# A change to a kernel

A Trainium2 kernel in Tile for eight cores. Each change is traced through the code before it is run; then its result is given, and at the end why.

## The inputs

From the reference program:

~~~python
kernel_name = 'mk_seq_postln_d1_jaxref_r8_d7400a'
~~~

The reference program's inputs, by name, type and shape, before any split over the cores:

~~~text
L0_attn_x: bfloat16 [4, 512, 128]
L0_attn_qkv_w: bfloat16 [384, 128]
L0_attn_qkv_b: bfloat16 [384]
L0_attn_fc_w: bfloat16 [128, 128]
L0_attn_fc_b: bfloat16 [128]
L0_ffn_w1_w: bfloat16 [512, 128]
L0_ffn_w1_s: bfloat16 [512]
L0_ffn_w2_w: bfloat16 [512, 128]
L0_ffn_w2_s: bfloat16 [512]
L0_ffn_h1_w: bfloat16 [512, 512]
L0_ffn_h1_s: bfloat16 [512]
L0_ffn_h2_w: bfloat16 [512, 512]
L0_ffn_h2_s: bfloat16 [512]
L0_ffn_w3_w: bfloat16 [128, 512]
L0_ffn_w3_s: bfloat16 [128]
~~~

## The kernel

This version passes the check below. Lines that stand in the diff are not repeated here, as marked.

~~~python
import math
import concourse.bass as bass
import concourse.tile as tile
from concourse import mybir
from concourse.libnrt import ArmIdentity
from concourse.kernels.custom_comms.operand import get_peer_info
AF = mybir.ActivationFunctionType
OP = mybir.AluOpType
AX = mybir.AxisListType
ENG = mybir.EngineType
F32 = mybir.dt.float32
BF = mybir.dt.bfloat16
SCALE = 8 ** -0.5
EPS = 1e-5
SHIFT = 70.0
ARMS = 128
def input_shard_spec():
    return {"L0_attn_x": (("core_a", "core_b"), None, None)}
def _rank_addr(arm, r):
    want = arm.logical - arm.logical % 8 + r
    for k in range(ARMS):
        a = ArmIdentity(k, n=ARMS)
        if a.logical == want and a.pa.rid == arm.pa.rid:
            return a.pa
    raise ValueError(want)
def kernel(tc, ins, outs):
    nc = tc.nc
# ... lines 28 to 370 stand in the diff
~~~

## The check

Each version is built for the chip and then run in the instruction-level simulator with its race detector on. The run must end, and the outputs must be finite and agree with the reference within bounds. A version can fail by a data race, a semaphore race, a deadlock, NaN or inf, wrong values, a read of memory that it has not written, or a refusal by the build. The simulator fills memory that was never written with NaN and refuses most reads of bytes that still belong to an earlier tile. Tile gives a tile its slot at its first write; tiles of one tag take their slots in the order in which the code first writes them, while other ready work may be reordered; a deadlock over slots is found when the kernel is built.

## Change 1, to the kernel above

~~~diff
--- before.py
+++ after.py
@@ -28,343 +28,419 @@
     out = outs[0]
     with tc.sbuf_pool(name="cst", bufs=1) as cst, tc.sbuf_pool(name="wrk", bufs=2) as wrk, \
             tc.psum_pool(name="ps", bufs=2) as ps, tc.sbuf_pool(name="pp", bufs=3) as pp:
-        every = cst.tile([128, 8, 2, 128], BF, name="every")
-        mine = [cst.tile([128, 128], BF, name=f"mine{t}") for t in range(2)]
-        nc.vector.memset(every[:], 0.0)
-        with tc.collective(replica_groups=[list(range(8))], shared_outs=[every[:]], sems=2) as cc:
-            with tc.manual_schedule(engines={ENG.PE, ENG.Activation}):
-                _body(tc, nc, ins, cst, wrk, ps, pp, every, mine, cc)
-        outv = out[:, :, :].flatten_outer_dims() if hasattr(out, "flatten_outer_dims") else None
+        order = {ENG.PE, ENG.Activation, ENG.DVE, ENG.Pool, ENG.SP}
+        k = _Kernel(tc, nc, ins, cst, wrk, ps, pp)
+        with tc.manual_schedule(engines=order):
+            k.start()
+        with tc.collective(replica_groups=[list(range(8))], shared_outs=[k.every[:]], sems=2) as cc:
+            k.cc = cc
+            with tc.manual_schedule(engines=order):
+                k.main()
         o2 = out[:, :, :].rearrange("b (r p t) e -> p (b r) t e", r=2, p=128)
-        nc.sync.dma_start(out=o2, in_=every[:])
-def _body(tc, nc, ins, cst, wrk, ps, pp, every, mine, cc):
-    x = ins["L0_attn_x"]
-    def ld(eng, shape, name, src):
-        t = cst.tile(shape, BF, name=name)
+        nc.sync.dma_start(out=o2, in_=k.every[:])
+class _Kernel:
+    def __init__(self, tc, nc, ins, cst, wrk, ps, pp):
+        self.tc, self.nc, self.ins, self.cst, self.wrk, self.ps, self.pp = tc, nc, ins, cst, wrk, ps, pp
+    def c(self, shape, name, dt=BF):
+        return self.cst.tile(shape, dt, name=name)
+    def ld(self, eng, shape, name, src):
+        t = self.c(shape, name)
         eng.dma_start(out=t[:], in_=src)
         return t
-    xk = ld(nc.sync, [128, 2, 2, 128], "xk", x[0, :, :].rearrange("(h p t) d -> p h t d", h=2, p=128))
-    wn = ld(nc.scalar, [128, 3, 128], "wn", ins["L0_attn_qkv_w"][:, :].rearrange("(c p) d -> p c d", p=128))
-    brow0 = ld(nc.sync, [1, 384], "brow0", ins["L0_attn_qkv_b"].rearrange("(o e) -> o e", o=1))
-    vb = cst.tile([128, 1], BF, name="vb")
-    nc.sync.dma_start(out=vb[:], in_=ins["L0_attn_qkv_b"].rearrange("(h s j) -> h j s", s=3, j=8)[:, :, 2])
-    fcw = ld(nc.sync, [128, 128], "fcw", ins["L0_attn_fc_w"][:, :])
-    col = lambda n: ins[n].rearrange("(p o) -> p o", p=128)
-    fcb = ld(nc.sync, [128, 1], "fcb", col("L0_attn_fc_b"))
-    wv4 = lambda n: ins[n][:, :].rearrange("(p c) d -> p c d", c=4)
-    w1n = ld(nc.sync, [128, 4, 128], "w1n", wv4("L0_ffn_w1_w"))
-    s1 = ld(nc.sync, [128, 4], "s1", col("L0_ffn_w1_s"))
-    w2n = ld(nc.sync, [128, 4, 128], "w2n", wv4("L0_ffn_w2_w"))
-    s2 = ld(nc.sync, [128, 4], "s2", col("L0_ffn_w2_s"))
-    h1n = ld(nc.sync, [128, 4, 512], "h1n", wv4("L0_ffn_h1_w"))
-    sh1 = ld(nc.sync, [128, 4], "sh1", col("L0_ffn_h1_s"))
-    h2n = ld(nc.sync, [128, 4, 512], "h2n", wv4("L0_ffn_h2_w"))
-    sh2 = ld(nc.sync, [128, 4], "sh2", col("L0_ffn_h2_s"))
-    w3n = ld(nc.sync, [128, 512], "w3n", ins["L0_ffn_w3_w"][:, :])
-    s3 = ld(nc.sync, [128, 1], "s3", col("L0_ffn_w3_s"))
-    nc.scalar.preload_act_table_set("natural_log_exp_and_others")
-    g = nc.gpsimd
-    ident = cst.tile([128, 128], BF, name="ident")
-    g.memset(ident[:], 0.0)
-    g.affine_select(out=ident[:], in_=ident[:], compare_op=OP.not_equal, fill=1.0, base=0,
-                    pattern=[[-1, 128]], channel_multiplier=1)
-    hm = cst.tile([128, 4, 2], F32, name="hm")
-    g.memset(hm[:], 1.0)
-    g.affine_select(out=hm[:], in_=hm[:], compare_op=OP.is_ge, fill=0.0, base=0,
-                    pattern=[[-32, 4], [-8, 2]], channel_multiplier=1)
-    g.affine_select(out=hm[:], in_=hm[:], compare_op=OP.is_ge, fill=0.0, base=7,
-                    pattern=[[32, 4], [8, 2]], channel_multiplier=-1)
-    spr = cst.tile([128, 4, 2], F32, name="spr")
-    g.memset(spr[:], 0.0)
-    g.affine_select(out=spr[:], in_=spr[:], compare_op=OP.not_equal, fill=1.0, base=-16,
-                    pattern=[[-32, 4], [-1, 2]], channel_multiplier=1)
-    wTp = cst.tile([128, 2, 8, 32], BF, name="wTp")
-    g.memset(wTp[:], 0.0)
-    bpad = cst.tile([1, 2, 8, 32], BF, name="bpad")
-    g.memset(bpad[:], 0.0)
-    g.memset(bpad[:, 1, :, 16:18], -1.0)
-    one1 = cst.tile([1, 512], BF, name="one1")
-    g.memset(one1[:], 1.0)
-    selN = cst.tile([128, 4, 32], BF, name="selN")
-    g.memset(selN[:], 0.0)
-    g.tensor_copy(selN[:, :, 16:18], hm[:])
-    tiny = cst.tile([128, 1], F32, name="tiny")
-    g.memset(tiny[:], 1e-30)
-    for i in range(2):
-        g.tensor_copy(bpad[:, i, :, 0:16].rearrange("o h (a j) -> o h a j", a=2),
-                      brow0[:].rearrange("o (h a s j) -> o s h a j", a=2, s=3, j=8)[:, i])
-    vaug = cst.tile([128, 4, 16, 9], BF, name="vaug")
-    g.memset(vaug[:, :, :, 8:9], 1.0)
-    eps = cst.tile([128, 1], F32, name="eps")
-    g.memset(eps[:], EPS)
-    nhalf = cst.tile([128, 1], F32, name="nhalf")
-    g.memset(nhalf[:], -0.5)
-    onesd = cst.tile([128, 128], BF, name="onesd")
-    g.memset(onesd[:], 1.0 / 128)
-    cen = cst.tile([128, 128], BF, name="cen")
-    g.tensor_scalar(cen[:], ident[:], 1.0 / 128, None, op0=OP.subtract)
-    cen2 = cst.tile([128, 128], BF, name="cen2")
-    g.tensor_scalar(cen2[:], cen[:], 2.0, None, op0=OP.mult)
-    msk = cst.tile([128, 2], F32, name="msk")
-    nc.vector.tensor_reduce(out=msk[:], in_=hm[:].rearrange("p g j -> p j g"), axis=AX.X, op=OP.add)
-    nc.vector.tensor_scalar(msk[:], msk[:], SCALE, None, op0=OP.mult)
-    m1 = cst.tile([128, 2], F32, name="m1")
-    nc.vector.tensor_reduce(out=m1[:], in_=spr[:].rearrange("p g j -> p j g"), axis=AX.X, op=OP.add)
-    off = cst.tile([128, 2], F32, name="off")
-    nc.vector.tensor_scalar(off[:], m1[:], -SHIFT, None, op0=OP.mult)
-    rb = cst.tile([128, 1], F32, name="rb")
-    nc.vector.tensor_scalar(rb[:], m1[:, 0:1], m1[:, 1:2], 1.0, op0=OP.add, op1=OP.subtract)
-    nc.vector.tensor_scalar(rb[:], rb[:], 200.0, math.log(SCALE), op0=OP.mult, op1=OP.add)
-    hb = nc.tensor.partition_id() % 2
-    xp = ps.tile([128, 512], BF, name="xp", tag="m")
-    for i in range(4):
-        nc.tensor.transpose(xp[:, i * 128:(i + 1) * 128], xk[:, i // 2, i % 2, :], ident[:])
-    xT = cst.tile([128, 512], BF, name="xT")
-    nc.vector.tensor_copy(xT[:], xp[:])
-    wp = ps.tile([128, 384], BF, name="wp", tag="m")
-    for i in range(3):
-        nc.tensor.transpose(wp[:, i * 128:(i + 1) * 128], wn[:, i, :], ident[:])
-    wpv = wp[:].rearrange("d (h a s j) -> d s h a j", a=2, s=3, j=8)
-    nc.vector.tensor_copy(wTp[:, 1, :, 0:16].rearrange("d h (a j) -> d h a j", a=2), wpv[:, 1])
-    nc.scalar.copy(wTp[:, 0, :, 0:16].rearrange("d h (a j) -> d h a j", a=2), wpv[:, 0])
-    wTv = cst.tile([128, 128], BF, name="wTv")
-    nc.scalar.copy(wTv[:].rearrange("d (h j) -> d h j", j=8), wp[:].rearrange("d (h s j) -> d s h j", s=3, j=8)[:, 2])
-    kT = [cst.tile([128, 512], BF, name=f"kT{i}") for i in range(2)]
-    qm0 = cst.tile([128, 2, 2, 2, 128], BF, name="qm0")
-    qm = [cst.tile([128, 2, 2, 128], BF, name=f"qmf{i}") for i in range(2)]
-    kq = [ps.tile([128, 2, 512], F32, name=f"kq{i}", tag="s") for i in range(2)]
-    for i in range(2):
-        nc.tensor.matmul(kq[i][:, 0], lhsT=bpad[:, 1, 4 * i:4 * i + 4].rearrange("o g r -> o (g r)"), rhs=one1[:], start=True, stop=False)
-        nc.tensor.matmul(kq[i][:, 1, 0:256], lhsT=bpad[:, 0, 4 * i:4 * i + 4].rearrange("o g r -> o (g r)"), rhs=one1[:, 0:256], start=True, stop=False)
-    for i in range(2):
-        nc.tensor.matmul(kq[i][:, 0], lhsT=wTp[:, 1, 4 * i:4 * i + 4].rearrange("d g r -> d (g r)"), rhs=xT[:], start=False, stop=True)
-        nc.tensor.matmul(kq[i][:, 1, 0:256], lhsT=wTp[:, 0, 4 * i:4 * i + 4].rearrange("d g r -> d (g r)"),
-                         rhs=xT[:, bass.ds(hb * 256, 256)], start=False, stop=True)
-        ksq = wrk.tile([128, 512], BF, name=f"ksq{i}", tag="ksq")
-        nc.scalar.activation(ksq[:], kq[i][:, 0], AF.Square)
-        qsq = wrk.tile([128, 256], BF, name=f"qsq{i}", tag="qsq")
-        nc.scalar.activation(qsq[:], kq[i][:, 1, 0:256], AF.Square)
-        kn = ps.tile([128, 512], F32, name=f"kn{i}", tag="m")
-        nc.tensor.matmul(kn[:], lhsT=selN[:].rearrange("p g r -> p (g r)"), rhs=ksq[:], start=True, stop=True)
-        qn = ps.tile([128, 256], F32, name=f"qn{i}", tag="m")
-        nc.tensor.matmul(qn[:], lhsT=selN[:].rearrange("p g r -> p (g r)"), rhs=qsq[:], start=True, stop=True)
-        nc.vector.tensor_copy(kT[i][:], kq[i][:, 0])
-        k2 = wrk.tile([128, 1], F32, name=f"k2{i}", tag="k2")
-        nc.vector.tensor_reduce(out=k2[:], in_=kn[:], axis=AX.X, op=OP.max)
-        for j in range(2):
-            nc.vector.tensor_scalar(qm0[:, i, :, j], kq[i][:, 1, 0:256].rearrange("p (t q) -> p t q", t=2),
-                                    msk[:, j:j + 1], off[:, j:j + 1], op0=OP.mult, op1=OP.add)
-        lq = wrk.tile([128, 256], F32, name=f"lq{i}", tag="lq")
-        nc.scalar.activation(lq[:], qn[:], AF.Ln, bias=tiny[:], scale=k2[:])
-        ct = wrk.tile([128, 2, 128], BF, name=f"ct{i}", tag="ct")
-        nc.scalar.activation(ct[:].rearrange("p t q -> p (t q)"), lq[:], AF.Exp, bias=rb[:], scale=0.5)
-        for j in range(2):
-            nc.vector.scalar_tensor_tensor(out=qm[i][:, :, j], in0=ct[:], scalar=m1[:, j:j + 1], in1=qm0[:, i, :, j],
-                                           op0=OP.mult, op1=OP.add)
-        if i == 0:
-            vp = ps.tile([128, 4, 16, 8], F32, name="vp", tag="y", bufs=1)
-            for kt in range(4):
-                nc.tensor.matmul(vp[:, kt], lhsT=xT[:, kt * 128:(kt + 1) * 128], rhs=wTv[:], start=True, stop=True)
-            nc.vector.tensor_copy(vaug[:, :, :, 0:8], vp[:])
+    def start(self):
+        nc, ins, g, v = self.nc, self.ins, self.nc.gpsimd, self.nc.vector
+        self.hb = nc.tensor.partition_id() % 2
+        x = ins["L0_attn_x"]
+        self.xk = self.ld(nc.sync, [128, 2, 2, 128], "xk", x[0, :, :].rearrange("(h p t) d -> p h t d", h=2, p=128))
+        self.wn = self.ld(nc.scalar, [128, 3, 128], "wn", ins["L0_attn_qkv_w"][:, :].rearrange("(c p) d -> p c d", p=128))
+        nc.scalar.preload_act_table_set("natural_log_exp_and_others")
+        col = lambda n: ins[n].rearrange("(p o) -> p o", p=128)
+        wv4 = lambda n: ins[n][:, :].rearrange("(p c) d -> p c d", c=4)
+        self.brow0 = self.ld(nc.sync, [1, 384], "brow0", ins["L0_attn_qkv_b"].rearrange("(o e) -> o e", o=1))
+        self.vb = self.c([128, 1], "vb")
+        nc.sync.dma_start(out=self.vb[:], in_=ins["L0_attn_qkv_b"].rearrange("(h s j) -> h j s", s=3, j=8)[:, :, 2])
+        self.fcw = self.ld(nc.sync, [128, 128], "fcw", ins["L0_attn_fc_w"][:, :])
+        self.fcb = self.ld(nc.sync, [128, 1], "fcb", col("L0_attn_fc_b"))
+        self.wsrc, self.ssrc = {}, {}
+        for n, full in (("1", "w1"), ("2", "w2"), ("h1", "h1"), ("h2", "h2")):
+            wide = 512 if n[0] == "h" else 128
+            self.ssrc[n] = self.ld(nc.sync, [128, 4], "s" + n, col(f"L0_ffn_{full}_s"))
+            self.wsrc[n] = self.ld(nc.sync, [128, 4, wide], "n" + n, wv4(f"L0_ffn_{full}_w"))
+        self.ssrc["3"] = self.ld(nc.sync, [128, 1], "s3", col("L0_ffn_w3_s"))
+        self.wsrc["3"] = self.ld(nc.sync, [128, 512], "n3", ins["L0_ffn_w3_w"][:, :])
+        self.zz = self.c([128, 512], "zz")
+        v.memset(self.zz[:], 0.0)
+        self.wTp = self.c([128, 2, 8, 32], "wTp")
+        v.memset(self.wTp[:], 0.0)
+        self.bpad = self.c([1, 2, 8, 32], "bpad")
+        v.memset(self.bpad[:], 0.0)
+        v.memset(self.bpad[:, 1, :, 16:18], -1.0)
+        self.one1 = self.c([1, 128], "one1")
+        v.memset(self.one1[:], 1.0)
+        self.every = self.c([128, 8, 2, 128], "every")
+        v.memset(self.every[:], 0.0)
+        self.mine = [self.c([128, 128], f"mine{t}") for t in range(2)]
+        self.ident = ident = self.c([128, 128], "ident")
+        g.memset(ident[:], 0.0)
+        hm = self.c([128, 4, 2], "hm", F32)
+        g.memset(hm[:], 1.0)
+        spr = self.c([128, 4, 2], "spr", F32)
+        g.memset(spr[:], 0.0)
+        self.selN = self.c([128, 4, 32], "selN")
+        g.memset(self.selN[:], 0.0)
+        g.affine_select(out=ident[:], in_=ident[:], compare_op=OP.not_equal, fill=1.0, base=0,
+                        pattern=[[-1, 128]], channel_multiplier=1)
+        g.affine_select(out=hm[:], in_=hm[:], compare_op=OP.is_ge, fill=0.0, base=0,
+                        pattern=[[-32, 4], [-8, 2]], channel_multiplier=1)
+        g.affine_select(out=hm[:], in_=hm[:], compare_op=OP.is_ge, fill=0.0, base=7,
+                        pattern=[[32, 4], [8, 2]], channel_multiplier=-1)
+        g.affine_select(out=spr[:], in_=spr[:], compare_op=OP.not_equal, fill=1.0, base=-16,
+                        pattern=[[-32, 4], [-1, 2]], channel_multiplier=1)
+        g.tensor_copy(self.selN[:, :, 16:18], hm[:])
+        self.tiny = self.c([128, 1], "tiny", F32)
+        g.memset(self.tiny[:], 1e-30)
+        self.eps = self.c([128, 1], "eps", F32)
+        g.memset(self.eps[:], EPS)
+        self.nhalf = self.c([128, 1], "nhalf", F32)
+        g.memset(self.nhalf[:], -0.5)
+        self.vaug = self.c([128, 4, 16, 9], "vaug")
+        g.memset(self.vaug[:, :, :, 8:9], 1.0)
+        self.onesd = self.c([128, 128], "onesd")
+        g.memset(self.onesd[:], 1.0 / 128)
+        self.msk = self.c([128, 2], "msk", F32)
+        v.tensor_reduce(out=self.msk[:], in_=hm[:].rearrange("p g j -> p j g"), axis=AX.X, op=OP.add)
+        v.tensor_scalar(self.msk[:], self.msk[:], SCALE, None, op0=OP.mult)
+        self.m1 = m1 = self.c([128, 2], "m1", F32)
+        v.tensor_reduce(out=m1[:], in_=spr[:].rearrange("p g j -> p j g"), axis=AX.X, op=OP.add)
+        self.rb = rb = self.c([128, 1], "rb", F32)
+        v.tensor_scalar(rb[:], m1[:, 0:1], m1[:, 1:2], 1.0, op0=OP.add, op1=OP.subtract)
+        v.tensor_scalar(rb[:], rb[:], 200.0, math.log(SCALE), op0=OP.mult, op1=OP.add)
+        self.off = self.c([128, 2], "off", F32)
+        v.tensor_scalar(self.off[:], m1[:], -SHIFT, None, op0=OP.mult)
+    def dummy(self, out, n=512):
+        self.nc.tensor.matmul(out, lhsT=self.zz[:, 0:128], rhs=self.zz[:, 0:n], start=True, stop=True)
+    def main(self):
+        nc, ps, wrk, v, a, pe = self.nc, self.ps, self.wrk, self.nc.vector, self.nc.scalar, self.nc.tensor
+        ident, wTp, vaug = self.ident, self.wTp, self.vaug
+        dm = ps.tile([128, 512], F32, name="dm", tag="y", bufs=1)
+        for _ in range(5):
+            self.dummy(dm[:])
+        xp = ps.tile([128, 512], BF, name="xp", tag="m")
+        for i in range(4):
+            pe.transpose(xp[:, i * 128:(i + 1) * 128], self.xk[:, i // 2, i % 2, :], ident[:])
+        self.xT = xT = self.c([128, 512], "xT")
+        v.tensor_copy(xT[:], xp[:])
+        wp = ps.tile([128, 384], BF, name="wp", tag="m")
+        for i in range(3):
+            pe.transpose(wp[:, i * 128:(i + 1) * 128], self.wn[:, i, :], ident[:])
+        wpv = wp[:].rearrange("d (h a s j) -> d s h a j", a=2, s=3, j=8)
+        v.tensor_copy(wTp[:, 1, :, 0:16].rearrange("d h (a j) -> d h a j", a=2), wpv[:, 1])
+        a.copy(wTp[:, 0, :, 0:16].rearrange("d h (a j) -> d h a j", a=2), wpv[:, 0])
+        for i in range(2):
+            v.tensor_copy(self.bpad[:, i, :, 0:16].rearrange("o h (a j) -> o h a j", a=2),
+                          self.brow0[:].rearrange("o (h a s j) -> o s h a j", a=2, s=3, j=8)[:, i])
+        bc = ps.tile([128, 2, 2], F32, name="bc", tag="o", bufs=1)
+        for i in range(2):
+            for s in range(2):
+                pe.matmul(bc[:, i, s:s + 1], lhsT=self.bpad[:, i, 4 * s:4 * s + 4].rearrange("o g r -> o (g r)"),
+                          rhs=self.one1[:, 0:1], start=True, stop=True)
+        bcol = self.c([128, 2, 2], "bcol", F32)
+        v.tensor_copy(bcol[:], bc[:])
+        offs = self.c([128, 2, 2], "offs", F32)
+        for s in range(2):
+            v.scalar_tensor_tensor(out=offs[:, s], in0=self.msk[:], scalar=bcol[:, 0, s:s + 1], in1=self.off[:],
+                                   op0=OP.mult, op1=OP.add)
+        wTv = self.c([128, 128], "wTv")
+        a.copy(wTv[:].rearrange("d (h j) -> d h j", j=8), wp[:].rearrange("d (h s j) -> d s h j", s=3, j=8)[:, 2])
+        kT = self.kT = [self.c([128, 512], f"kT{i}") for i in range(2)]
+        qm0 = [[self.c([128, 2, 128], f"qz{i}{t}") for t in range(2)] for i in range(2)]
+        qm = self.qm = [[self.c([128, 2, 128], f"qm{i}{t}") for t in range(2)] for i in range(2)]
+        selN = self.selN[:].rearrange("p g r -> p (g r)")
+        kq = [ps.tile([128, 2, 512], F32, name=f"kq{i}", tag="s") for i in range(2)]
+        def proj(i):
+            pe.matmul(kq[i][:, 0], lhsT=wTp[:, 1, 4 * i:4 * i + 4].rearrange("d g r -> d (g r)"), rhs=xT[:], start=True, stop=True)
+            pe.matmul(kq[i][:, 1, 0:256], lhsT=wTp[:, 0, 4 * i:4 * i + 4].rearrange("d g r -> d (g r)"),
+                      rhs=xT[:, bass.ds(self.hb * 256, 256)], start=True, stop=True)
+        def qz(i, t):
+            for j in range(2):
+                v.tensor_scalar(qm0[i][t][:, j], kq[i][:, 1, t * 128:(t + 1) * 128],
+                                self.msk[:, j:j + 1], offs[:, i, j:j + 1], op0=OP.mult, op1=OP.add)
+        def qfin(i, t, ct):
+            for j in range(2):
+                v.scalar_tensor_tensor(out=qm[i][t][:, j], in0=ct, scalar=self.m1[:, j:j + 1], in1=qm0[i][t][:, j],
+                                       op0=OP.mult, op1=OP.add)
+        qsq = [self.c([128, 256], f"qsq{i}") for i in range(2)]
+        ksq = [self.c([128, 512], f"ksq{i}") for i in range(2)]
+        k2 = [self.c([128, 1], f"k2{i}", F32) for i in range(2)]
+        proj(0)
+        a.activation(ksq[0][:], kq[0][:, 0], AF.Square, bias=bcol[:, 1, 0:1])
+        a.activation(qsq[0][:], kq[0][:, 1, 0:256], AF.Square, bias=bcol[:, 0, 0:1])
+        proj(1)
+        qz(0, 0)
+        v.tensor_scalar(kT[0][:], kq[0][:, 0], bcol[:, 1, 0:1], None, op0=OP.add)
+        kn = ps.tile([128, 512], F32, name="kn0", tag="m")
+        pe.matmul(kn[:], lhsT=selN, rhs=ksq[0][:], start=True, stop=True)
+        qn0 = ps.tile([128, 256], F32, name="qn0", tag="m")
+        pe.matmul(qn0[:], lhsT=selN, rhs=qsq[0][:], start=True, stop=True)
+        v.tensor_reduce(out=k2[0][:], in_=kn[:], axis=AX.X, op=OP.max)
+        vp = ps.tile([128, 4, 16, 8], F32, name="vp", tag="y", bufs=1)
+        for kt in range(4):
+            pe.matmul(vp[:, kt], lhsT=xT[:, kt * 128:(kt + 1) * 128], rhs=wTv[:], start=True, stop=True)
+        lq = self.c([128, 128], "lq", F32)
+        a.activation(lq[:], qn0[:, 0:128], AF.Ln, bias=self.tiny[:], scale=k2[0][:])
+        ct = self.c([128, 128], "ct")
+        a.activation(ct[:], lq[:], AF.Exp, bias=self.rb[:], scale=0.5)
+        qz(0, 1)
+        qfin(0, 0, ct[:])
+        v.tensor_scalar(kT[1][:], kq[1][:, 0], bcol[:, 1, 1:2], None, op0=OP.add)
+        a.activation(qsq[1][:], kq[1][:, 1, 0:256], AF.Square, bias=bcol[:, 0, 1:2])
+        nc.gpsimd.tensor_tensor(ksq[1][:], kT[1][:], kT[1][:], op=OP.mult)
+        qz(1, 0)
+        self.consts2()
+        self.S(0)
+        qk = self.c([128, 384], "qk", F32)
+        v.tensor_scalar(qk[:, 0:128], qn0[:, 128:256], k2[0][:], 1e-30, op0=OP.mult, op1=OP.add)
+        self.EX(0)
+        qz(1, 1)
+        self.S(1)
+        v.tensor_copy(vaug[:, :, :, 0:8], vp[:])
+        qn1 = ps.tile([128, 256], F32, name="qn1", tag="m")
+        pe.matmul(qn1[:], lhsT=selN, rhs=qsq[1][:], start=True, stop=True)
+        kn = ps.tile([128, 512], F32, name="kn1", tag="m")
+        pe.matmul(kn[:], lhsT=selN, rhs=ksq[1][:], start=True, stop=True)
+        v.tensor_reduce(out=k2[1][:], in_=kn[:], axis=AX.X, op=OP.max)
+        v.tensor_scalar(qk[:, 128:384], qn1[:], k2[1][:], 1e-30, op0=OP.mult, op1=OP.add)
+        def late_guard():
+            a.activation(qk[:], qk[:], AF.Ln)
+            ctr = self.c([128, 384], "ctr")
+            a.activation(ctr[:], qk[:], AF.Exp, bias=self.rb[:], scale=0.5)
+            qfin(1, 0, ctr[:, 128:256])
+            qfin(0, 1, ctr[:, 0:128])
+            qfin(1, 1, ctr[:, 256:384])
+        h = lambda n, c: (lambda: self.hprep(n, c))
+        fill = {
+            0: [self.fcprep], 1: [lambda: self.wprep12("1", 1.0)], 2: [lambda: self.wprep12("2", 0.5)],
+            3: [h("h1", 0)], 4: [h("h1", 1)], 5: [h("h1", 2)], 6: [h("h1", 3)],
+            7: [lambda: self.norm(0), h("h2", 0)], 8: [lambda: self.ycpre(0), h("h2", 1)], 9: [h("h2", 2)],
+            10: [lambda: self.fc(0), h("h2", 3)], 11: [lambda: self.ln1a(0), self.w3prep], 12: [lambda: self.ln1b(0)],
+        }
+        for n in range(16):
+            if n:
+                self.EX(n)
+            if n == 1:
+                late_guard()
+            if n + 2 < 16:
+                self.S(n + 2)
+            self.AV(n)
+            if n < 14:
+                self.dummy_o(n)
+            for f in fill.get(n, []):
+                f()
+        self.norm(1)
+        self.ycpre(1)
+        self.l12(0)
+        self.fc(1)
+        self.ln1a(1)
+        self.ln1b(1)
+        a.preload_act_table_set("gelu_and_others")
+        self.l12(1)
+        g0 = self.glu(0)
+        g1 = self.glu(1)
+        p0 = self.hl(0, "h1", g0)
+        r0 = self.gelu(0, "h1", p0)
+        p1 = self.hl(1, "h1", g1)
+        r1 = self.gelu(1, "h1", p1)
+        p0 = self.hl(0, "h2", r0)
+        r0 = self.gelu(0, "h2", p0)
+        p1 = self.hl(1, "h2", r1)
+        f0 = self.fin(0, r0)
+        r1 = self.gelu(1, "h2", p1)
+        self.ln2(0, f0)
+        self.send(0)
+        f1 = self.fin(1, r1)
+        self.ln2(1, f1)
+        self.send(1)
+    def consts2(self):
+        g, s = self.nc.gpsimd, self
+        s.cen = s.c([128, 128], "cen")
+        g.tensor_scalar(s.cen[:], s.ident[:], 1.0 / 128, None, op0=OP.subtract)
+        s.cen2 = s.c([128, 128], "cen2")
+        g.tensor_scalar(s.cen2[:], s.cen[:], 2.0, None, op0=OP.mult)
+        s.dg, s.wt = {}, {}
+        def diags(n, cs, extra=1.0, base=None):
+            f = s.c([128, cs], f"sf{n}", F32)
+            g.tensor_copy(f[:], s.ssrc[n][:])
+            for k in range(cs):
+                d = s.dg[n, k] = s.c([128, 128], f"dg{n}{k}")
+                g.tensor_scalar(d[:], (base or s.ident)[:], f[:, k:k + 1], extra, op0=OP.mult, op1=OP.mult)
+        diags("1", 4)
+        diags("2", 4, 0.5)
+        diags("h1", 4)
+        diags("h2", 4)
+        diags("3", 1, 1.0, s.cen)
     chunks = [(t, st, gp, kp) for t in range(2) for st in range(2) for gp in range(2) for kp in range(2)]
-    sp = {}
-    pt = {}
-    o = {}
-    def S(n):
-        t, st, gp, kp = chunks[n]
-        sp[n] = ps.tile([128, 2, 2, 2, 128], F32, name=f"s{n}", tag="s")
+    def S(self, n):
+        t, st, gp, kp = self.chunks[n]
+        if n == 0:
+            self.sp, self.pt, self.o, self.yc, self.x1, self.ab, self.on = {}, {}, {}, {}, {}, {}, {}
+        sp = self.sp[n] = self.ps.tile([128, 2, 2, 2, 128], F32, name=f"s{n}", tag="s")
         for kk in range(2):
             for b in range(2):
                 r = 32 * (2 * gp + b)
                 k0 = (2 * kp + kk) * 128
-                nc.tensor.matmul(sp[n][:, b, kk], lhsT=kT[st][r:r + 32, k0:k0 + 128],
-                                 rhs=qm[st][r:r + 32, t], start=True, stop=True)
-    def EX(n):
-        pt[n] = pp.tile([128, 2, 2, 2, 128], BF, name=f"p{n}", tag="p")
-        nc.scalar.activation(pt[n][:], sp[n][:], AF.Exp)
-    def AV(n):
-        t, st, gp, kp = chunks[n]
-        if t not in o:
-            o[t] = ps.tile([128, 16, 9], F32, name=f"o{t}", tag="o", bufs=1)
+                self.nc.tensor.matmul(sp[:, b, kk], lhsT=self.kT[st][r:r + 32, k0:k0 + 128],
+                                      rhs=self.qm[st][t][r:r + 32], start=True, stop=True)
+    def EX(self, n):
+        self.pt[n] = self.pp.tile([128, 2, 2, 2, 128], BF, name=f"p{n}", tag="p")
+        self.nc.scalar.activation(self.pt[n][:], self.sp[n][:], AF.Exp)
+    def AV(self, n):
+        t, st, gp, kp = self.chunks[n]
+        if t not in self.o:
+            self.o[t] = self.ps.tile([128, 512], F32, name=f"o{t}", tag="o", bufs=1)
+        ov = self.o[t][:, 0:144].rearrange("p (h j) -> p h j", j=9)
         for kk in range(2):
             for b in range(2):
                 for j in range(2):
                     h = 8 * st + 2 * (2 * gp + b) + j
                     kt = 2 * kp + kk
-                    nc.tensor.matmul(o[t][:, h], lhsT=pt[n][:, b, kk, j], rhs=vaug[:, kt, h],
-                                     start=(kt == 0 and h == 0), stop=(kt == 3), skip_group_check=True)
-    def diag(name, s, c, extra=1.0, base=None):
-        d = wrk.tile([128, 128], BF, name=name, tag="diag", bufs=6)
-        nc.gpsimd.tensor_scalar(d[:], (base or ident)[:], s[:, c:c + 1], extra, op0=OP.mult, op1=OP.mult)
-        return d
-    wt = {}
-    def fcprep():
+                    self.nc.tensor.matmul(ov[:, h], lhsT=self.pt[n][:, b, kk, j], rhs=self.vaug[:, kt, h],
+                                          start=(kt == 0 and h == 0), stop=(kt == 3), skip_group_check=True)
+    def dummy_o(self, n):
+        t = self.chunks[n][0]
+        self.nc.tensor.matmul(self.o[t][:, 144:512], lhsT=self.zz[:, 0:128], rhs=self.zz[:, 0:368],
+                              start=False, stop=False, skip_group_check=True)
+    def fcprep(self):
+        nc, ps = self.nc, self.ps
         fp = ps.tile([128, 128], F32, name="fp", tag="m")
-        nc.tensor.matmul(fp[:], lhsT=fcw[:], rhs=cen[:], start=True, stop=True)
-        fcT = cst.tile([128, 128], BF, name="fcT")
+        nc.tensor.matmul(fp[:], lhsT=self.fcw[:], rhs=self.cen[:], start=True, stop=True)
+        fcT = self.wt["fc"] = self.c([128, 128], "fcT")
         nc.vector.tensor_copy(fcT[:], fp[:])
+    def bprep(self):
+        nc, ps = self.nc, self.ps
         bp = ps.tile([1, 128], F32, name="bp", tag="m")
-        nc.tensor.matmul(bp[:], lhsT=vb[:], rhs=fcT[:], start=True, stop=False)
-        nc.tensor.matmul(bp[:], lhsT=fcb[:], rhs=cen[:], start=False, stop=True)
-        brow = cst.tile([1, 128], BF, name="brow")
-        nc.vector.tensor_copy(brow[:], bp[:])
-        wt["fc"], wt["b"] = fcT, brow
-    sf = {}
-    def wprep12(name, src, s, extra):
-        if name not in sf:
-            f = cst.tile([128, 4], F32, name=f"sf{name}")
-            nc.gpsimd.tensor_copy(f[:], s[:])
-            sf[name] = f
-        p = ps.tile([128, 4, 128], F32, name=f"p{name}", tag="m")
+        nc.tensor.matmul(bp[:], lhsT=self.vb[:], rhs=self.wt["fc"][:], start=True, stop=False)
+        nc.tensor.matmul(bp[:], lhsT=self.fcb[:], rhs=self.cen[:], start=False, stop=True)
+        self.brow = self.c([1, 128], "brow")
+        nc.vector.tensor_copy(self.brow[:], bp[:])
+    def wprep12(self, name, extra):
+        nc = self.nc
+        if name == "1":
+            self.bprep()
+        p = self.ps.tile([128, 4, 128], F32, name=f"p{name}", tag="m")
         for c in range(4):
-            d = diag(f"d{name}{c}", sf[name], c, extra)
-            nc.tensor.matmul(p[:, c], lhsT=src[:, c, :], rhs=d[:], start=True, stop=True)
-        w = cst.tile([128, 4, 128], BF, name=f"T{name}")
+            nc.tensor.matmul(p[:, c], lhsT=self.wsrc[name][:, c, :], rhs=self.dg[name, c][:], start=True, stop=True)
+        w = self.wt[name] = self.c([128, 4, 128], f"T{name}")
         nc.vector.tensor_copy(w[:], p[:])
-        wt[name] = w
-    def hprep(name, src, s, c):
-        if name not in sf:
-            f = cst.tile([128, 4], F32, name=f"sf{name}")
-            nc.gpsimd.tensor_copy(f[:], s[:])
-            sf[name] = f
-            wt[name] = cst.tile([128, 4, 4, 128], BF, name=f"T{name}")
-        d = diag(f"d{name}{c}", sf[name], c)
-        p = ps.tile([128, 4, 128], F32, name=f"p{name}{c}", tag="m")
-        sv = src[:, c, :].rearrange("o (i k) -> o k i", k=4)
+    def hprep(self, name, c):
+        nc = self.nc
+        if c == 0:
+            self.wt[name] = self.c([128, 4, 4, 128], f"T{name}")
+        p = self.ps.tile([128, 4, 128], F32, name=f"p{name}{c}", tag="m")
+        sv = self.wsrc[name][:, c, :].rearrange("o (i k) -> o k i", k=4)
         for k in range(4):
-            nc.tensor.matmul(p[:, k], lhsT=sv[:, k], rhs=d[:], start=True, stop=True)
-        nc.vector.tensor_copy(wt[name][:, :, c, :], p[:])
-    def w3prep():
-        f = cst.tile([128, 1], F32, name="sf3")
-        nc.gpsimd.tensor_copy(f[:], s3[:])
-        d = diag("d3", f, 0, base=cen)
-        p = ps.tile([128, 4, 128], F32, name="p3", tag="m")
-        sv = w3n[:].rearrange("o (i k) -> o k i", k=4)
+            nc.tensor.matmul(p[:, k], lhsT=sv[:, k], rhs=self.dg[name, c][:], start=True, stop=True)
+        nc.vector.tensor_copy(self.wt[name][:, :, c, :], p[:])
+    def w3prep(self):
+        nc = self.nc
+        p = self.ps.tile([128, 4, 128], F32, name="p3", tag="m")
+        sv = self.wsrc["3"][:].rearrange("o (i k) -> o k i", k=4)
         for k in range(4):
-            nc.tensor.matmul(p[:, k], lhsT=sv[:, k], rhs=d[:], start=True, stop=True)
-        w = cst.tile([128, 4, 128], BF, name="T3")
+            nc.tensor.matmul(p[:, k], lhsT=sv[:, k], rhs=self.dg["3", 0][:], start=True, stop=True)
+        w = self.wt["3"] = self.c([128, 4, 128], "T3")
         nc.vector.tensor_copy(w[:], p[:])
-        wt["3"] = w
-    oT, yc, x1, R, ab, gg1, hh = {}, {}, {}, {}, {}, {}, {}
-    def norm(t):
+    def norm(self, t):
+        nc, wrk, ps = self.nc, self.wrk, self.ps
+        ov = self.o[t][:, 0:144].rearrange("p (h j) -> p h j", j=9)
         rc = wrk.tile([128, 16, 1], F32, name=f"rc{t}", tag="rc")
-        nc.vector.reciprocal(rc[:], o[t][:, :, 8:9])
+        nc.vector.reciprocal(rc[:], ov[:, :, 8:9])
         on = wrk.tile([128, 16, 8], BF, name=f"on{t}", tag="on")
-        nc.vector.tensor_tensor(on[:], o[t][:, :, 0:8], rc[:].to_broadcast([128, 16, 8]), op=OP.mult)
-        yc[t] = ps.tile([128, 128], F32, name=f"yc{t}", tag="y", bufs=1)
-        nc.tensor.matmul(yc[t][:], lhsT=cen2[:], rhs=xT[:, bass.ds(hb * 256 + t * 128, 128)], start=True, stop=False)
-        nc.tensor.matmul(yc[t][:], lhsT=wt["b"][:], rhs=one1[:, 0:128], start=False, stop=False)
+        nc.vector.tensor_tensor(on[:], ov[:, :, 0:8], rc[:].to_broadcast([128, 16, 8]), op=OP.mult)
+        self.on[t] = on
+    def ycpre(self, t):
+        nc, wrk, ps = self.nc, self.wrk, self.ps
+        yc = self.yc[t] = ps.tile([128, 128], F32, name=f"yc{t}", tag="y", bufs=1)
+        nc.tensor.matmul(yc[:], lhsT=self.cen2[:], rhs=self.xT[:, bass.ds(self.hb * 256 + t * 128, 128)], start=True, stop=False)
+        nc.tensor.matmul(yc[:], lhsT=self.brow[:], rhs=self.one1[:], start=False, stop=False)
+    def fc(self, t):
+        nc, wrk, ps = self.nc, self.wrk, self.ps
         tp = ps.tile([128, 128], BF, name=f"tp{t}", tag="m")
-        nc.tensor.transpose(tp[:], on[:].rearrange("p h j -> p (h j)"), ident[:])
-        oT[t] = wrk.tile([128, 128], BF, name=f"oT{t}", tag="oT")
-        nc.vector.tensor_copy(oT[t][:], tp[:])
-        nc.tensor.matmul(yc[t][:], lhsT=wt["fc"][:], rhs=oT[t][:], start=False, stop=True)
-    def ln1(t):
+        nc.tensor.transpose(tp[:], self.on[t][:].rearrange("p h j -> p (h j)"), self.ident[:])
+        oT = wrk.tile([128, 128], BF, name=f"oT{t}", tag="oT")
+        nc.vector.tensor_copy(oT[:], tp[:])
+        nc.tensor.matmul(self.yc[t][:], lhsT=self.wt["fc"][:], rhs=oT[:], start=False, stop=True)
+    def ln1a(self, t):
+        nc, wrk, ps = self.nc, self.wrk, self.ps
         sq = wrk.tile([128, 128], BF, name=f"sq{t}", tag="sq")
-        nc.scalar.activation(sq[:], yc[t][:], AF.Square)
-        vp_ = ps.tile([128, 128], F32, name=f"var{t}", tag="m")
-        nc.tensor.matmul(vp_[:], lhsT=onesd[:], rhs=sq[:], start=True, stop=True)
+        nc.scalar.activation(sq[:], self.yc[t][:], AF.Square)
+        self.var = ps.tile([128, 128], F32, name=f"var{t}", tag="m")
+        nc.tensor.matmul(self.var[:], lhsT=self.onesd[:], rhs=sq[:], start=True, stop=True)
+    def ln1b(self, t):
+        nc, wrk = self.nc, self.wrk
         lv = wrk.tile([128, 128], F32, name=f"lv{t}", tag="lv")
-        nc.scalar.activation(lv[:], vp_[:], AF.Ln, bias=eps[:])
-        R_ = wrk.tile([128, 128], F32, name=f"R{t}", tag="R")
-        nc.scalar.activation(R_[:], lv[:], AF.Exp, scale=-0.5)
-        x1[t] = wrk.tile([128, 128], BF, name=f"x1{t}", tag="x1")
-        nc.vector.tensor_tensor(x1[t][:], yc[t][:], R_[:], op=OP.mult)
-    def l12(t):
-        abt = ps.tile([128, 2, 4, 128], F32, name=f"ab{t}", tag="s")
-        a, b = abt[:, 0], abt[:, 1]
-        for c in range(4):
-            nc.tensor.matmul(a[:, c], lhsT=wt["1"][:, c], rhs=x1[t][:], start=True, stop=True)
-        for c in range(4):
-            nc.tensor.matmul(b[:, c], lhsT=wt["2"][:, c], rhs=x1[t][:], start=True, stop=True)
-        ab[t] = (a, b)
-    def glu_act(t):
+        nc.scalar.activation(lv[:], self.var[:], AF.Ln, bias=self.eps[:])
+        R = wrk.tile([128, 128], F32, name=f"R{t}", tag="R")
+        nc.scalar.activation(R[:], lv[:], AF.Exp, scale=-0.5)
+        self.x1[t] = wrk.tile([128, 128], BF, name=f"x1{t}", tag="x1")
+        nc.vector.tensor_tensor(self.x1[t][:], self.yc[t][:], R[:], op=OP.mult)
+    def l12(self, t):
+        ab = self.ab[t] = self.ps.tile([128, 2, 4, 128], F32, name=f"ab{t}", tag="s")
+        for hf in range(2):
+            for i in range(2):
+                for c in (2 * hf, 2 * hf + 1):
+                    self.nc.tensor.matmul(ab[:, i, c], lhsT=self.wt["12"[i]][:, c], rhs=self.x1[t][:],
+                                          start=True, stop=True)
+    def glu(self, t):
+        nc, wrk, ab = self.nc, self.wrk, self.ab[t]
         th = wrk.tile([128, 4, 128], F32, name=f"th{t}", tag="th")
-        nc.scalar.activation(th[:], ab[t][0], AF.Tanh, scale=0.5)
         u = wrk.tile([128, 4, 128], F32, name=f"u{t}", tag="u")
-        nc.vector.scalar_tensor_tensor(out=u[:], in0=th[:], scalar=1.0, in1=ab[t][0], op0=OP.add, op1=OP.mult)
         gt = wrk.tile([128, 4, 128], BF, name=f"g{t}", tag="g")
-        nc.vector.tensor_tensor(gt[:], u[:], ab[t][1], op=OP.mult)
-        gg1[t] = gt
-    def hl(t, name, src):
-        p = ps.tile([128, 4, 128], F32, name=f"h{name}{t}", tag="m")
-        for c in range(4):
-            for k in range(4):
-                nc.tensor.matmul(p[:, c], lhsT=wt[name][:, k, c], rhs=src[:, k], start=(k == 0), stop=(k == 3))
+        for s in (slice(0, 2), slice(2, 4)):
+            nc.scalar.activation(th[:, s], ab[:, 0, s], AF.Tanh, scale=0.5)
+            nc.vector.scalar_tensor_tensor(out=u[:, s], in0=th[:, s], scalar=1.0, in1=ab[:, 0, s], op0=OP.add, op1=OP.mult)
+            nc.vector.tensor_tensor(gt[:, s], u[:, s], ab[:, 1, s], op=OP.mult)
+        return gt
+    def hl(self, t, name, src):
+        p = self.ps.tile([128, 4, 128], F32, name=f"h{name}{t}", tag="m")
+        first = True
+        for ks, cs in (((0, 1), (0, 1, 2, 3)), ((2, 3), (0, 1)), ((2, 3), (2, 3))):
+            for k in ks:
+                for c in cs:
+                    self.nc.tensor.matmul(p[:, c], lhsT=self.wt[name][:, k, c], rhs=src[:, k], start=first,
+                                          stop=(k == 3), skip_group_check=True)
+                    first = False
         return p
-    def gelu(t, name, p):
-        r = wrk.tile([128, 4, 128], BF, name=f"r{name}{t}", tag="r" + name)
-        nc.scalar.activation(r[:], p[:], AF.Gelu)
+    def gelu(self, t, name, p):
+        r = self.wrk.tile([128, 4, 128], BF, name=f"r{name}{t}", tag="r" + name)
+        for s in (slice(0, 2), slice(2, 4)):
+            self.nc.scalar.activation(r[:, s], p[:, s], AF.Gelu)
         return r
-    def fin(t, src):
-        f = ps.tile([128, 129], F32, name=f"f{t}", tag="m")
+    def fin(self, t, src):
+        nc = self.nc
+        f = self.ps.tile([128, 129], F32, name=f"f{t}", tag="o" if t else "y", bufs=1)
         nc.vector.memset(f[:, 128:129], (128 * EPS) ** 0.5)
-        nc.tensor.matmul(f[:, 0:128], lhsT=x1[t][:], rhs=cen[:], start=True, stop=False)
+        nc.tensor.matmul(f[:, 0:128], lhsT=self.x1[t][:], rhs=self.cen[:], start=True, stop=False)
         for k in range(4):
-            nc.tensor.matmul(f[:, 0:128], lhsT=src[:, k], rhs=wt["3"][:, k], start=False, stop=(k == 3))
+            nc.tensor.matmul(f[:, 0:128], lhsT=src[:, k], rhs=self.wt["3"][:, k], start=False, stop=(k == 3))
         return f
-    def ln2(t, f):
+    def ln2(self, t, f):
+        nc, wrk = self.nc, self.wrk
         j2 = wrk.tile([128, 129], BF, name=f"j2{t}", tag="j2")
         ss = wrk.tile([128, 1], F32, name=f"ss{t}", tag="ss")
         nc.scalar.activation(j2[:], f[:], AF.Square, scale=128 ** -0.5, accum_out=ss[:])
         rs = wrk.tile([128, 1], F32, name=f"rs{t}", tag="rs")
-        nc.gpsimd.tensor_tensor(rs[:], ss[:], nhalf[:], op=OP.pow)
-        nc.vector.tensor_scalar(mine[t][:], f[:, 0:128], rs[:], None, op0=OP.mult)
-        nc.vector.tensor_copy(every[:, 0, t, :], mine[t][:])
-    def send(t):
+        nc.gpsimd.tensor_tensor(rs[:], ss[:], self.nhalf[:], op=OP.pow)
+        nc.vector.tensor_scalar(self.mine[t][:], f[:, 0:128], rs[:], None, op0=OP.mult)
+        nc.vector.tensor_copy(self.every[:, 0, t, :], self.mine[t][:])
+    def send(self, t):
+        tc, cc, every = self.tc, self.cc, self.every
         for arm in tc.SwitchCoreId([ENG.Pool], n=ARMS):
             r = arm.logical % 8
             if r != 0:
                 pi = get_peer_info(arm.pa, _rank_addr(arm, 0))
-                cc.remote_dma(every[:, r, t, :], mine[t][:], remote_sem=cc.sems[t], pid=pi.peer_pid,
+                cc.remote_dma(every[:, r, t, :], self.mine[t][:], remote_sem=cc.sems[t], pid=pi.peer_pid,
                               routing_id=pi.peer_routing_id, dma_engine_mask=pi.peer_dma_mask)
             elif t == 1:
                 tot = sum(bin(get_peer_info(_rank_addr(arm, k), arm.pa).peer_dma_mask).count("1") for k in range(1, 8))
                 cc.wait_entry_barrier(synchronizes=[every[:]])
                 for u in range(2):
                     cc.wait_inc(cc.sems[u], tot, acquire=[every[:, :, u, :]])
-    fill = {
-        0: [lambda: fcprep()],
-        1: [lambda: wprep12("1", w1n, s1, 1.0)],
-        2: [lambda: wprep12("2", w2n, s2, 0.5)],
-        3: [lambda: hprep("h1", h1n, sh1, 0)],
-        4: [lambda: hprep("h1", h1n, sh1, 1)],
-        5: [lambda: hprep("h1", h1n, sh1, 2)],
-        6: [lambda: hprep("h1", h1n, sh1, 3)],
-        7: [lambda: hprep("h2", h2n, sh2, 0)],
-        8: [lambda: hprep("h2", h2n, sh2, 1)],
-        9: [lambda: norm(0)],
-        10: [lambda: hprep("h2", h2n, sh2, 2)],
-        11: [lambda: ln1(0)],
-        12: [lambda: hprep("h2", h2n, sh2, 3)],
-        13: [lambda: w3prep()],
-    }
-    S(0)
-    S(1)
-    for n in range(16):
-        EX(n)
-        if n + 2 < 16:
-            S(n + 2)
-        AV(n)
-        for f in fill.get(n, []):
-            f()
-    norm(1)
-    l12(0)
-    ln1(1)
-    glu_act(0)
-    p = hl(0, "h1", gg1[0])
-    r1_0 = gelu(0, "h1", p)
-    l12(1)
-    glu_act(1)
-    p = hl(0, "h2", r1_0)
-    r2_0 = gelu(0, "h2", p)
-    p = hl(1, "h1", gg1[1])
-    r1_1 = gelu(1, "h1", p)
-    f = fin(0, r2_0)
-    ln2(0, f)
-    send(0)
-    p = hl(1, "h2", r1_1)
-    r2_1 = gelu(1, "h2", p)
-    f = fin(1, r2_1)
-    ln2(1, f)
-    send(1)
~~~

### Trace

1. The hunks, in order.
- `kernel` splits into `k.start()` outside the collective and `k.main()` inside it. Both sit under `manual_schedule` for all five engines.
- Loads and constants are rebuilt as attributes. `one1` shrinks to `[1,128]`. `zz`, `bc`, `bcol`, `offs`, `qk` and `ctr` are new.
- The q/k biases leave the PSUM accumulation and become per-partition columns. `qm` splits by (i, t).
- The diagonals are all built in `consts2`.
- The filler table moves, `dummy` and `dummy_o` are added, and `o` grows to 512 columns.
- `l12`, `glu`, `hl` and `gelu` work in halves. `fin` moves to tags "y" and "o".

2. PSUM space. Tag "s" has 4 KiB tiles × 2, which is 4 banks. "m" has 2 banks, and "y" and "o" one each. The sum is 8 banks, so it fits. `o` at 512 fp32 is exactly one bank. SBUF growth is small: 17 diagonals of 256 B per partition plus a few KiB.

3. Does any name repeat in `cst` (bufs=1), which would share one slot? "s1", "n1", "sh1", "nh1", "s3", "n3", "qz00", "qm00", "qsq0", "ksq0", "k20", "sf1", "dg10", "dgh10", "T1", "Th1", "ct", "ctr", "cen" and "cen2" are all distinct. No slot is contended.

4. Bias columns. `bc[:, i, s:s+1]` is `bpad[:, i, 4*s:4*s+4]` transposed by a K=1 product with 1. i=0 is q and i=1 is k, which matches `[:, i]` of `o s h a j`. Four `start=True` writes share one bank. The flag clears bits and not data (the Trainium skill, PSUM), and each group is a single matmul, so all four columns survive.
`kT[0]` adds `bcol[:, 1, 0:1]`. In rows 16 and 17 the projection is 0, because `wTp` is zero there, and `bpad` is -1, so kT = -1 as before.
For q, (q+b)·msk + off equals q·msk + (b·msk + off), and `offs[:, s]` holds exactly that for both j. `qz(i,t)` reads `offs[:, i, j:j+1]`, the right index.

5. Guard values. For rows outside 16 and 17, `rb` is (0-1)·200 + ln(SCALE), about -201. The Ln input is 0·0 + 1e-30, so Ln gives about -69. The Exp argument is then about -236 and the result is 0, so there is no inf. Rows 16 and 17 get rb = ln(SCALE).
`qk[:, 0:128]` is `qn0[:, 128:256]` (i=0, t=1), and 128:384 is i=1 with t=0 and 1. `qfin(1,0, ctr[:,128:256])`, `qfin(0,1, ctr[:,0:128])` and `qfin(1,1, ctr[:,256:384])` agree with this.

6. Is each `qm` written before `S` reads it? Chunk n is 8t+4st+2gp+kp. S(0) to S(3) need qm[0][0], from `qfin(0,0)`. S(4) is issued at n=2 and needs qm[1][0], from `late_guard` at n=1. S(8) at n=6 and S(12) at n=10 come later still. All are written earlier in the code.

7. Tag "m" slots run xp, wp, kn0, qn0, qn1, kn1, fp, bp and so on. kn0 waits for the xT copy. qn0 waits for the wp readers, whose last is the ACT `wTv` copy, placed before the Squares. qn1 waits for the k2[0] reduce. kn1 waits for qn0's last reader, the first `qk` op, which precedes it on DVE and needs nothing later. fp waits for the k2[1] reduce, which needs kn1, already issued on PE. No cycle forms.

8. Tag "s": kq0, kq1, s0, s1. S(0) waits for `qz(0,1)` and kT[0]. S(1) waits for `qz(1,1)`, placed before it, and for the Square of kq1 on ACT, which precedes EX(0). S(2) waits for EX(0), which needs S(0) only. At n=1, `late_guard` puts Ln and Exp after EX(1), and DVE stalls at `qfin`. EX(1) needs S(1), which needs only earlier work. At n=15, EX(15) uses S(15) from n=13. `pp` holds three slots, so EX(3) waits for AV(0), which is earlier on PE.

9. Tag "o": bc, o0, o1, f1. AV(0) waits for the `bcol` copy. AV(8) waits for `norm(0)`, queued at n=7 on DVE before anything that needs AV(8). f1 waits for `norm(1)`.
Tag "y": dm, vp, yc0, yc1, f0. vp is freed by the vaug copy before AV(0), yc0 by x1[0] at n=12, and yc1 by `ln1b(1)`. Every release lies ahead of the next first write.

10. Does `dummy_o` damage sums? AV(0) starts with h=0, kt=0 and `start=True`, which clears the bank's bits. The dummy then overwrites columns 144:512 with 0 and adds 0 afterwards, never touching 0:144. At n=8 the new tile starts again at h=0, kt=0. NaN in unwritten PSUM is overwritten, not added to, and `norm` reads only `[:, 0:144]`. The stale bits left by `bc` are cleared the same way.

11. `hl`: only the first matmul has `start=True`. k=0 for c=1,2,3 finds clear bits and overwrites, then k=1 adds. The (2,3) passes cover c 0,1 and then 2,3. Each c gets k=0..3 once. p fills its bank alone, so the result is the old sum.

12. `l12` and `glu`: i picks the bank and hf the half. All writes precede `glu` in code, so same-bank readers wait for them. `var0` at n=11 holds one "m" slot until `ln1b(0)` at n=12 while p3 uses the other. tp1 comes after the loop. The tail order on PE (h1/0, h1/1, h2/0, h2/1) needs only earlier `glu` and Gelu results, and ACT follows the same order.

13. Operands: `ksq[1]` on gpsimd reads only SBUF, as do the diagonals. DVE ops take one PSUM tensor at most, and scalars are fp32 columns. `one1[:]` is 128 wide where `ycpre` needs 128. `self.wt` and `self.dg` exist from `consts2`, before `fcprep`. The dictionaries exist from S(0), before EX(0).

14. Tables: `preload_act_table_set("gelu_and_others")` follows the last Ln and Exp. Tanh and Square follow it. The Trainium skill says a pass puts a load before each activation that needs one, so at worst there is an extra load.

15. Collective: `every` is zeroed in `start`, before entry. Pool in code order runs rs[0], send(0), rs[1], send(1). Rank 0 waits only in send(1), and the other ranks' sends do not need it. `mine[t]` is written before its send and never rewritten. How the builder places ready signals under a fully manual Pool queue is not printed. `hb` is computed on PE before the collective and only read later.

16. Weighing: no printed line yields a fault. The riskiest new access is `dummy_o` beside the live attention sums, closed by `start=(kt == 0 and h == 0)` and the column range 144:512. The remaining doubt is the all-engine manual order around the collective. The forecast is a pass.

Verdict before the run: it passes the check (chance of passing: 80 in 100).

### Result

The version passed the check.

## Why change 1 passed

A near version deadlocked:

~~~text
concourse.bass_interp.DeadlockException: Deadlock detected!
Tile o1_551 (needed by I-552, InstMatmult from kernel.py::305) is waiting for a slot of tag 'o' of pool 'ps' (bufs=1); all of that tag's slots are held by o0_358.
If the tiles on a line above must be live at the same time, raise bufs= for their tag or give some of them another tag.
Core 0, ins I-553, InstMatmult from kernel.py::305 deadlocked waiting for instruction I-552, InstMatmult from kernel.py::305 to start in instruction I-553
Core 0, ins I-554, InstMatmult from kernel.py::305 deadlocked waiting for instruction I-552, InstMatmult from kernel.py::305 to start in instruction I-554
[cut]
~~~

From that version to this one:

~~~diff
--- before.py
+++ after.py
@@ -222,5 +222,5 @@
             0: [self.fcprep], 1: [lambda: self.wprep12("1", 1.0)], 2: [lambda: self.wprep12("2", 0.5)],
             3: [h("h1", 0)], 4: [h("h1", 1)], 5: [h("h1", 2)], 6: [h("h1", 3)],
-            7: [h("h2", 0)], 8: [h("h2", 1)], 9: [lambda: self.norm(0), h("h2", 2)],
+            7: [lambda: self.norm(0), h("h2", 0)], 8: [lambda: self.ycpre(0), h("h2", 1)], 9: [h("h2", 2)],
             10: [lambda: self.fc(0), h("h2", 3)], 11: [lambda: self.ln1a(0), self.w3prep], 12: [lambda: self.ln1b(0)],
         }
@@ -238,4 +238,5 @@
                 f()
         self.norm(1)
+        self.ycpre(1)
         self.l12(0)
         self.fc(1)
@@ -355,8 +356,10 @@
         on = wrk.tile([128, 16, 8], BF, name=f"on{t}", tag="on")
         nc.vector.tensor_tensor(on[:], ov[:, :, 0:8], rc[:].to_broadcast([128, 16, 8]), op=OP.mult)
+        self.on[t] = on
+    def ycpre(self, t):
+        nc, wrk, ps = self.nc, self.wrk, self.ps
         yc = self.yc[t] = ps.tile([128, 128], F32, name=f"yc{t}", tag="y", bufs=1)
         nc.tensor.matmul(yc[:], lhsT=self.cen2[:], rhs=self.xT[:, bass.ds(self.hb * 256 + t * 128, 128)], start=True, stop=False)
         nc.tensor.matmul(yc[:], lhsT=self.brow[:], rhs=self.one1[:], start=False, stop=False)
-        self.on[t] = on
     def fc(self, t):
         nc, wrk, ps = self.nc, self.wrk, self.ps
~~~

The tightest place is tag "o" with `bufs=1`. AV(8) first writes o1, so on PE it waits until the `norm(0)` reads release o0. The change adds `ENG.DVE` to the manual order, so DVE runs in code order. The line that keeps this safe is `7: [lambda: self.norm(0), h("h2", 0)]`. On DVE, the reciprocal and multiply that read o0 follow only work whose PE inputs are queued before AV(8), and AV(7) is already issued.

The near version had `9: [lambda: self.norm(0), h("h2", 2)]`. There the DVE copy for n=8, in `h("h2", 1)`, stood before `norm(0)`. It needs hprep matmuls that PE issues after AV(8), while AV(8) waits for `norm(0)`. The message names this slot: `o1_551`, needed by I-552, waits while "all of that tag's slots are held by o0_358". The DVE half of the cycle is read from the code, since the printed part of the message does not name it.

The passing kernel also had `norm(0)` at 9 and one "o" slot. Its `manual_schedule(engines={ENG.PE, ENG.Activation})` left DVE free to run `norm(0)` ahead of that copy.

The deciding rule comes from the code and message: one slot, two fixed engine orders. Splitting off `ycpre` does not touch the o0 reads; that `norm(0)` at 7 would pass unsplit is likely, not run.

The trace in hindsight. Step 9 decided it: "`norm(0)`, queued at n=7 on DVE before anything that needs AV(8)" is the exact guard. Step 16 ranks `dummy_o` as the riskiest access, though the near run shows the o slot was the narrower one.

Step 15 is false in "Rank 0 waits only in send(1)" as far as the arrivals go: there `cc.wait_entry_barrier` waits for the entry barrier, but `cc.wait_inc` executes nothing by default and holds no engine. It makes later accesses of `every`, such as the final output DMA, wait for the count.

Recounted and correct: 8 banks, 17 diagonals, an Exp argument near -236, S(4) at n=2 and S(8) at n=6. Step 15 left open where ready signals go on a manual Pool queue; the pass settles that for the simulator only. Step 14's table loads on a chip stay not run.

To carry over. When an engine is added to the manual order, check each single-slot tag: the old tile's last reads on that engine must come before any instruction there that depends on work queued behind the next tile's first write.
